# A change to a kernel

A Trainium2 kernel in raw Bass for eight cores. Each change is traced through the code before it is run; then its result is given, and at the end why.

## The inputs

From the reference program:

~~~python
kernel_name = 'mk_seq_postln_d1_jaxref_1024_c0ec82'
~~~

The reference program's inputs, by name, type and shape, before any split over the cores:

~~~text
L0_attn_resid: float32 [8, 4096, 1024]
L0_attn_W_Q: float32 [1024, 16, 64]
L0_attn_W_K: float32 [1024, 8, 64]
L0_attn_W_V: float32 [1024, 8, 64]
L0_attn_W_out: float32 [64, 16, 1024]
L0_attn_b_out: float32 [1024]
L0_ffn_wqkv: float32 [2, 1024, 1536]
L0_ffn_q_scale: float32 [2, 64]
L0_ffn_k_scale: float32 [2, 64]
L0_ffn_wo: float32 [2, 512, 1024]
L0_ffn_ln_g: float32 [2, 1024]
L0_ffn_ln_b: float32 [2, 1024]
L0_ffn_w1: float32 [2, 1024, 5460]
L0_ffn_b1: float32 [2, 5460]
L0_ffn_w2: float32 [2, 2730, 1024]
L0_ffn_b2: float32 [2, 1024]
~~~

## The kernel

This version passes the check below. Parts that the changes do not touch are left out, as marked.

~~~python
import numpy as np
import ml_dtypes
from contextlib import ExitStack
import concourse.bass as bass
import concourse.mybir as mybir
from concourse.bass_utils import run_bass_kernel_spmd
F32 = mybir.dt.float32
BF16 = mybir.dt.bfloat16
AF = mybir.ActivationFunctionType
ALU = mybir.AluOpType
T = 4096
D = 1024
NC = 8
QB = 512
NQB = T // QB
EPS = 1e-5
XW = 4160
XO = 64
NJ = 22
JW = [128] * 21 + [42]
HID = 2730
DEBUG = False
class Count:
    def __init__(self, sem):
        self.sem = sem
        self.val = 0
def p1_step_parts(b, s):
    if s < 4 * b:
        return [(s, 0, 512, 0, None)]
    if s == 4 * b:
        return [(4 * b, 0, 512, 0, 0)]
    if s == 4 * b + 1:
        return [(4 * b + 1, 128, 384, 128, 128), (4 * b + 3, 384, 128, 0, 0)]
    return [(4 * b + 2, 256, 256, 256, 256)]
def p1_first_col(b, s):
    return 256 if s == 4 * b + 2 else 0
def p1_plan():
    steps, start = [], []
    for b in range(NQB):
        start.append(len(steps))
        for p in range(8):
            for s in range(4 * b + 3):
                steps.append((b, p, s))
    start.append(len(steps))
    parts = {}
    def put(it, unit, c0=0, c1=NC):
        parts.setdefault(it, []).append((unit, c0, c1))
    def spread(its, group):
        pieces = []
        for u in group:
            n = 1 if u[0] in ("AT", "CT") else NC
            pieces += [(u, c) for c in range(n)]
        for i, (u, c) in enumerate(pieces):
            it = its[(i * len(its)) // len(pieces)]
            if u[0] in ("AT", "CT"):
                put(it, u)
            elif it in parts and parts[it][-1][0] == u and parts[it][-1][2] == c:
                parts[it][-1] = (u, parts[it][-1][1], c + 1)
            else:
                put(it, u, c, c + 1)
    for b in range(NQB):
        nxt, bef = b + 1 < NQB, b >= 1
        n = 4 * b + 3
        K = [("K", b + 1, i) for i in range(4)] if nxt else []
        V = [("V", b + 1, i) for i in range(4)] if nxt else []
# ... lines 66 to 75 stand in the diff
                put(i0, ("Q", b + 1, p - 1))
            spread(range(i0 + 1, i0 + n) if n > 3 else range(i0, i0 + n), groups[p])
    for i in range(8):
        put(start[NQB] + 6 + i // 2, ("W", NQB - 1, i))
    for i in range(4):
        put(start[NQB] + 14 + i, ("CT", NQB - 1, i))
    return steps, start, parts
def p1_outer_attention(nc, dr, ident_bf, mk):
    ctx = ExitStack()
    en = ctx.enter_context
    sems = []
    def sem(n):
        sems.append(nc.alloc_semaphore(name="p1_" + n))
        return sems[-1]
    wq_s = en(nc.sbuf_tensor("a_wq", [128, NC, D], BF16))
    wk_s = en(nc.sbuf_tensor("a_wk", [128, NC, 512], BF16))
    wv_s = en(nc.sbuf_tensor("a_wv", [128, NC, 512], BF16))
    wo_s = en(nc.sbuf_tensor("a_wo", [128, NC, D], BF16))
    bo_s = en(nc.sbuf_tensor("a_bo", [128, D], F32))
    kt = en(nc.sbuf_tensor("a_kt", [128, 4, T], BF16))
    vt = en(nc.sbuf_tensor("a_vt", [128, T // 128, 4, 192], BF16))
    qt = en(nc.sbuf_tensor("a_qt", [128, 8, 512], BF16))
    xT = en(nc.sbuf_tensor("a_xT", [128, NC, 512], BF16))
    xin = en(nc.sbuf_tensor("a_xin", [128, 2, D], BF16))
    pt = en(nc.sbuf_tensor("a_pt", [128, 4, 2, 512], BF16))
    zc = en(nc.sbuf_tensor("a_zc", [128, 2, 512], F32))
    rd = en(nc.sbuf_tensor("a_rd", [128, 512], F32))
    zt = en(nc.sbuf_tensor("a_zt", [128, 2, 8, 512], BF16))
    y = en(nc.sbuf_tensor("a_y", [128, 4, D], F32))
    yb = en(nc.sbuf_tensor("a_yb", [128, 2, D], BF16))
    xs = en(nc.sbuf_tensor("a_xs", [128, NC, 256], BF16))
    st = en(nc.sbuf_tensor("a_st", [128, 4, 12], F32))
    mv = en(nc.sbuf_tensor("a_mv", [128, 4, 4], F32))
# ... lines 109 to 115 stand in the diff
    x1_out = [sem(f"x1_out{i}") for i in range(4)]
    xt_out = sem("xt_out")
    ones_set = sem("ones_set")
    res_set = sem("res_set")
    s_done = sem("s_done")
    e_done = sem("e_done")
    pv_done = sem("pv_done")
    z_copied = sem("z_copied")
    den_ln = sem("den_ln")
    den_inv = sem("den_inv")
    zt_done = sem("zt_done")
    f_done = sem("f_done")
    f_free = sem("f_free")
    y_var = sem("y_var")
    y_ln = sem("y_ln")
    y_rstd = sem("y_rstd")
    y_norm = sem("y_norm")
    yb_set = sem("yb_set")
    v_own = sem("v_own")
    steps, start, parts = p1_plan()
    NG = len(steps)
    last_it = max(max(parts), NG + 4)
    n_st = lambda b: 4 * b + 3
    pair_last = [start[b] + (p + 1) * n_st(b) - 1 for b in range(NQB) for p in range(8)]
    pv_at = {}
# ... lines 141 to 147 stand in the diff
    w_tile_it = {}
    for it in units:
        for kind, b, i in units[it]:
            if kind == "W" and i % 2 == 1:
                w_tile_it[b, i // 2] = it
    def unit_done(kind, b, i):
        return unit_no[kind, b, i] + 1
    with nc.Block() as blk:
        @blk.gpsimd
        def _(g):
            def load_x(tile):
                if tile >= 2:
                    g.wait_ge(f_done, unit_done("AT", (tile - 2) // 4, (tile - 2) % 4))
                g.dma_start(xin[:, tile % 2, :], dr["resid"][tile * 128:(tile + 1) * 128, :]
                            ).then_inc(x_in[tile % 2], 16)
# ... lines 163 to 187 stand in the diff
            sy.dma_start(bo_s[:, :], dr["bout"]).then_inc(bo_in, 16)
            for i in range(4):
                sy.dma_start(y[:, i, :], dr["resid"][i * 128:(i + 1) * 128, :]
                             ).then_inc(xr_in[i], 16)
            def store_x1(b, i):
                t0 = (4 * b + i) * 128
                sy.wait_ge(y_norm, 4 * b + i + 1)
                sy.dma_start(dr["x1"][1 + t0:1 + t0 + 128, :], y[:, i, :]).then_inc(x1_out[i], 16)
            def store_xT(b, h):
                t0 = b * 512 + h * 256
                sy.wait_ge(f_free, unit_done("CT", b, 2 * h + 1))
                sy.dma_start(dr["xT1"][:, XO + t0:XO + t0 + 256]
                             .rearrange("(c p) j -> p c j", p=128), xs[:, :, :]
                             ).then_inc(xt_out, 16)
            for b in range(NQB):
                for i in range(3):
                    store_x1(b, i)
                store_xT(b, 0)
                store_x1(b, 3)
                for i in range(4):
                    if b + 1 < NQB:
                        t0 = (4 * (b + 1) + i) * 128
                        sy.wait_ge(x1_out[i], 16 * (b + 1))
                        sy.wait_ge(yb_set, 4 * b + i + 1)
                        sy.dma_start(y[:, i, :], dr["resid"][t0:t0 + 128, :]
                                     ).then_inc(xr_in[i], 16)
                store_xT(b, 1)
            for i in range(4):
                sy.wait_ge(x1_out[i], 16 * NQB)
            sy.wait_ge(xt_out, 32 * NQB)
        @blk.tensor
        def _(t):
            def wait_bank(n):
                if n >= 2:
                    t.wait_ge(f_free, n - 1)
            def unit(kind, b, i, c0=0, c1=NC):
                n = unit_no[kind, b, i]
                out = ps_f[n % 2]
                if c0 == 0:
                    wait_bank(n)
                if kind == "AT":
                    tile = 4 * b + i
                    t.wait_ge(x_in[tile % 2], 16 * (tile // 2 + 1))
                    for c in range(NC):
                        inst = t.transpose(out[:, :].bitcast(BF16)[:, c * 128:(c + 1) * 128],
                                           xin[:, tile % 2, c * 128:(c + 1) * 128],
                                           ident_bf[:, :])
                elif kind == "CT":
                    t.wait_ge(yb_set, 4 * b + i + 1)
                    for c in range(NC):
                        inst = t.transpose(out[:, :].bitcast(BF16)[:, c * 128:(c + 1) * 128],
                                           yb[:, i % 2, c * 128:(c + 1) * 128], ident_bf[:, :])
                elif kind == "K":
                    if c0 == 0:
                        t.wait_ge(w_in[0], 16)
                        t.wait_ge(f_free, unit_done("AT", b, 3))
                    for c in range(c0, c1):
                        inst = t.matmul(out[:, :], wk_s[:, c, i * 128:(i + 1) * 128], xT[:, c, :],
                                        start=(c == 0), stop=(c == NC - 1))
# ... lines 247 to 259 stand in the diff
                                        start=(c == 0), stop=(c == NC - 1))
                else:
                    if c0 == 0:
                        t.wait_ge(w_in[3], 64)
                        t.wait_ge(zt_done, 16 * (b + 1))
                    tile, h = i // 2, i % 2
                    for c in range(c0, c1):
                        inst = t.matmul(out[:, :], zt[:, b % 2, c, tile * 128:(tile + 1) * 128],
                                        wo_s[:, c, h * 512:(h + 1) * 512],
                                        start=(c == 0), stop=(c == NC - 1))
                if c1 == NC:
                    inst.then_inc(f_done, 1)
            def scores(g):
                b, p, s = steps[g]
                if g >= 2:
                    t.wait_ge(e_done, g - 1)
                if s == 0:
                    t.wait_ge(f_free, unit_done("Q", b, p))
                    if p == 0:
                        t.wait_ge(f_free, unit_done("K", b, 3))
                parts = p1_step_parts(b, s)
                masked = [q for q in parts if q[4] is not None]
                for n, (k, q0, w, c0, _m) in enumerate(parts):
                    for h in range(2):
                        inst = t.matmul(ps_s[g % 2][:, h, c0:c0 + w],
                                        kt[h * 64:h * 64 + 64, p // 2, k * 128:(k + 1) * 128],
                                        qt[h * 64:h * 64 + 64, p, q0:q0 + w],
                                        start=(n == 0), stop=not masked, skip_group_check=True)
                for n, (_k, _q, _w, _c, m) in enumerate(masked):
                    for h in range(2):
                        inst = t.matmul(ps_s[g % 2][:, h, m:m + 128], ident_bf[:, :], mk[:, :],
                                        start=False, stop=(n == len(masked) - 1),
                                        skip_group_check=True)
                inst.then_inc(s_done, 1)
            def values(g):
                b, p, s = steps[g]
                pi = 8 * b + p
                t.wait_ge(e_done, g + 1)
                if s == 0:
                    t.wait_ge(ones_set, 1)
                    t.wait_ge(f_free, unit_done("V", b, 3))
                    if pi >= 1:
                        t.wait_ge(z_copied, 2 * pi)
                parts = p1_step_parts(b, s)
                for n, (k, q0, w, c0, _m) in enumerate(parts):
                    for h in range(2):
                        inst = t.matmul(ps_z[h][:, q0:q0 + w],
                                        vt[:, k, p // 2, h * 64:h * 64 + 128],
                                        pt[:, g % 4, h, c0:c0 + w],
                                        start=(s == 0 and n == 0),
                                        stop=(s == n_st(b) - 1), skip_group_check=True)
                inst.then_inc(pv_done, 1)
            for u in first_units:
                unit(*u)
            for it in range(last_it + 1):
                if it < NG:
                    scores(it)
                for u, c0, c1 in parts.get(it, []):
                    unit(*u, c0, c1)
                for g in pv_at.get(it, []):
                    values(g)
        @blk.scalar
        def _(s):
            def den(pi):
                s.wait_ge(z_copied, 2 * (pi + 1))
                if pi >= 1:
                    s.wait_ge(zt_done, 2 * pi)
                s.activation(rd[0:64, :], zc[64:128, 0, :], AF.Ln).then_inc(den_ln, 1)
                s.activation(rd[64:128, :], zc[0:64, 1, :], AF.Ln).then_inc(den_ln, 1)
                s.wait_ge(den_ln, 2 * (pi + 1))
                s.activation(rd[:, :], rd[:, :], AF.Exp, scale=-1.0).then_inc(den_inv, 1)
            def rstd(b, i):
                n = 4 * b + i
                s.wait_ge(y_var, n + 1)
                s.activation(mv[:, i, 2:3], mv[:, i, 2:3], AF.Ln).then_inc(y_ln, 1)
                s.wait_ge(y_ln, n + 1)
                s.activation(mv[:, i, 3:4], mv[:, i, 2:3], AF.Exp, scale=-0.5
                             ).then_inc(y_rstd, 1)
            for it in range(last_it + 4):
                if it < NG:
# ... lines 340 to 346 left out
                for pi in range(8 * NQB):
# ... lines 348 to 353 left out
        def _(v):
            own = Count(v_own)
            def unit_out(kind, b, i):
# ... lines 357 to 359 left out
                if kind == "AT":
                    if i == 0 and b >= 1:
                        v.wait_ge(f_done, unit_done("Q", b - 1, 7))
                    v.tensor_copy(xT[:, :, i * 128:(i + 1) * 128],
                                  src[:, :].bitcast(BF16).rearrange("p (c j) -> p c j", c=NC)
                                  ).then_inc(f_free, 1)
                elif kind == "CT":
# ... lines 367 to 369 left out
                    v.tensor_copy(xs[:, :, (i % 2) * 128:(i % 2) * 128 + 128],
                                  src[:, :].bitcast(BF16).rearrange("p (c j) -> p c j", c=NC)
                                  ).then_inc(f_free, 1)
                elif kind == "K":
                    v.tensor_copy(kt[:, i, b * 512:(b + 1) * 512], src[:, :]).then_inc(f_free, 1)
                elif kind == "V":
                    v.tensor_copy(
                        bass.AP(vt, (4 * b + i) * 768,
                                [[(T // 128) * 768, 128], [192, 4], [128, 2], [1, 64]]),
                        src[:, :].rearrange("p (a e d) -> p a e d", a=4, e=2)
                    ).then_inc(f_free, 1)
                elif kind == "Q":
                    if b >= 1:
                        v.wait_ge(s_done, pair_last[8 * (b - 1) + i] + 1)
                    v.tensor_copy(qt[:, i, :], src[:, :]).then_inc(f_free, 1)
                else:
                    tile, h = i // 2, i % 2
                    v.wait_ge(res_set, 4 * b + tile + 1)
                    v.tensor_tensor(y[:, tile, h * 512:(h + 1) * 512], src[:, :],
                                    y[:, tile, h * 512:(h + 1) * 512], ALU.add
                                    ).then_inc(f_free, 1)
                    v.wait_ge(f_free, n + 1)
# ... lines 392 to 407 left out
            def z_scale(pi):
                b, p = pi // 8, pi % 8
                v.wait_ge(den_inv, pi + 1)
                if b >= 2:
                    v.wait_ge(f_done, unit_done("W", b - 2, 7))
# ... lines 413 to 416 left out
            def normalize(b, i):
# ... lines 418 to 422 left out
                if n >= 2:
                    v.wait_ge(f_done, unit_done("CT", (n - 2) // 4, (n - 2) % 4))
# ... lines 425 to 427 left out
            for it in range(last_it + 6):
                for pi in range(8 * NQB):
# ... lines 430 to 433 left out
                for pi in range(8 * NQB):
# ... lines 435 to 456 left out
def p2_plan():
    steps, start = [], []
    for tb in range(NQB):
# ... lines 460 to 465 left out
    def new_block(tb):
        return ([("QK", tb, m) for m in range(8)] + [("V", tb, i) for i in range(4)]
                + [("SS", tb, 0)] + [("IB", tb, m) for m in (0, 4, 1, 5, 2, 6, 3, 7)])
    for tb in range(NQB):
        qk = [("QK", tb + 1, m) for m in range(8)] if tb + 1 < NQB else []
        rest = new_block(tb + 1)[8:] if tb + 1 < NQB else []
        wo = [("W", tb - 1, i) for i in range(8)] if tb else []
# ... lines 473 to 479 left out
        weight = {"QK": 8, "V": 8, "SS": 8, "IB": 1, "W": 4}
# ... lines 481 to 486 left out
    for i in range(8):
        units.setdefault(start[NQB] + 5 + i // 2, []).append(("W", NQB - 1, i))
    return steps, start, units, new_block(0)
def p2_inner_attention(nc, dr, layer, x_in_d, xT_d, x_out_d, ident_bf, mk_i):
# ... lines 491 to 494 left out
    def sem(n):
        sems.append(nc.alloc_semaphore(name=f"p2{L}_{n}"))
        return sems[-1]
    sb = lambda n, shape, dt: en(nc.sbuf_tensor(f"b{L}_{n}", shape, dt))
# ... lines 499 to 513 left out
    vt = sb("vt", [128, 12, 4, 192], BF16)
# ... lines 515 to 531 left out
    ones_set = sem("ones_set")
# ... lines 533 to 554 left out
    pair_last = [start[tb] + (p + 1) * n_st(tb) - 1 for tb in range(NQB) for p in range(4)]
# ... lines 556 to 564 left out
    def unit_done(kind, tb, i):
        return unit_no[kind, tb, i] + 1
    with nc.Block() as blk:
        @blk.gpsimd
        def _(g):
# ... lines 570 to 593 left out
            g.memset(vt[:, :, :, 64:128], 1.0).then_inc(ones_set, 1)
            g.wait_ge(con_in, 48)
            for tb in range(NQB):
# ... lines 597 to 600 left out
        def _(sy):
            def load_x(tb):
                if tb >= 2:
                    sy.wait_ge(f_done, max(unit_done("V", tb - 2, 3), unit_done("QK", tb - 2, 7)))
                c0 = XO + tb * 512
                sy.dma_start(xs[:, tb % 2, 0:4, :],
                             xT_d[0:512, c0:c0 + 512].rearrange("(c p) j -> p c j", p=128)
                             ).then_inc(x_in[tb % 2], 16)
                sy.dma_start(xs[:, tb % 2, 4:8, :],
                             xT_d[512:1024, c0 - 1:c0 + 511]
                             .rearrange("(c p) j -> p c j", p=128)).then_inc(x_in[tb % 2], 16)
# ... lines 612 to 621 left out
            load_x(0)
# ... lines 623 to 626 left out
            load_x(1)
# ... lines 628 to 630 left out
            for tb in range(NQB):
                if tb >= 1:
                    for i in range(4):
                        t0 = 1 + (4 * (tb - 1) + i) * 128
                        sy.wait_ge(f_out, out_of("W", tb - 1, 2 * i + 1))
                        sy.dma_start(x_out_d[t0:t0 + 128, :], xr[:, i, :]).then_inc(x_out[i], 16)
                if tb + 2 < NQB:
                    load_x(tb + 2)
# ... lines 639 to 642 left out
            for i in range(4):
                t0 = 1 + (4 * (NQB - 1) + i) * 128
                sy.wait_ge(f_out, out_of("W", NQB - 1, 2 * i + 1))
                sy.dma_start(x_out_d[t0:t0 + 128, :], xr[:, i, :]).then_inc(x_out[i], 16)
            for i in range(4):
                sy.wait_ge(x_out[i], 16 * NQB)
        @blk.tensor
        def _(t):
            def unit(kind, tb, i):
# ... lines 652 to 659 left out
                if kind in ("QK", "V"):
# ... lines 661 to 666 left out
                elif kind == "V":
# ... lines 668 to 713 left out
            def values(g):
# ... lines 715 to 717 left out
                if s == 0:
                    t.wait_ge(ones_set, 1)
                    t.wait_ge(f_out, out_of("V", tb, 3))
                    if pi >= 1:
                        t.wait_ge(z_copied, 2 * pi)
                for n, (k, q0, w, _m, _a) in enumerate(p2_step_parts(tb, s)):
                    c0 = p2_column(tb, s, n, q0)
                    for h in range(2):
                        inst = t.matmul(ps_z[h][:, q0:q0 + w],
                                        vt[:, key_tile(tb, k), p, h * 64:h * 64 + 128],
# ... lines 728 to 740 left out
        def _(s):
            def take_qk(tb, m):
# ... lines 743 to 752 left out
                if tb >= 1:
                    s.wait_ge(f_done, unit_done("SS", tb - 1, 0))
                s.activation(sq[:, m, :], qf[:, n % 4, :], AF.Square).then_inc(sq_set, 1)
            def norm(tb):
# ... lines 757 to 760 left out
                if tb >= 1:
                    s.wait_ge(f_done, unit_done("IB", tb - 1, 7))
# ... lines 763 to 776 left out
            for it in range(last_it + 4):
# ... lines 778 to 791 left out
                for pi in range(4 * NQB):
# ... lines 793 to 795 left out
        def _(v):
            def unit_out(kind, tb, i):
# ... lines 798 to 813 left out
                if kind == "V":
                    if tb >= 2:
                        v.wait_ge(pv_done, start[tb - 1])
                    v.tensor_copy(
                        bass.AP(vt, ((4 * tb + i) % 12) * 768,
# ... lines 819 to 844 left out
            def z_scale(pi):
                tb, p = pi // 4, pi % 4
                v.wait_ge(den_inv, pi + 1)
                if tb >= 2:
                    v.wait_ge(f_done, unit_done("W", tb - 2, 7))
# ... lines 850 to 856 left out
            for it in range(last_it + 4):
                for pi in range(4 * NQB):
# ... lines 859 to 862 left out
                for pi in range(4 * NQB):
# ... lines 864 to 884 left out
def p3_inner_ffn(nc, dr, layer, x_in_d, x_out_d, xT_out_d, x1_d, out_d, ident_bf):
# ... lines 886 to 890 left out
    def sem(n):
        sems.append(nc.alloc_semaphore(name=f"p3{L}_{n}"))
        return sems[-1]
    sb = lambda n, shape, dt: en(nc.sbuf_tensor(f"c{L}_{n}", shape, dt))
# ... lines 895 to 959 left out
    def unit_done(*u):
        return unit_no[u] + 1
    with nc.Block() as blk:
        @blk.gpsimd
        def _(g):
            def load_w1(n):
                q, j, a = n // (2 * NJ), (n % (2 * NJ)) // 2, n % 2
                if n >= NW:
                    old = n - NW
                    g.wait_ge(m_done, unit_done("ga"[old % 2], old // (2 * NJ),
# ... lines 970 to 1127 left out
        def _(s):
# ... lines 1129 to 1134 left out
            def turned(kind, q, i):
# ... lines 1136 to 1138 left out
                if kind == "h":
                    s.wait_ge(con_in, 48)
                    if q >= 1:
                        s.wait_ge(m_done, unit_done("a", q - 1, NJ - 1, 1))
# ... lines 1143 to 1188 left out
        def _(v):
# ... lines 1190 to 1211 left out
            def gate(q, j, h):
# ... lines 1213 to 1215 left out
                if q >= 1 and j == 0:
                    v.wait_ge(m_done, unit_done("y", q - 1, NT - 1, 1))
# ... lines 1218 to 1279 left out
def build_program():
# ... lines 1281 to 1293 left out
    dr = {}
    dr["resid"] = given("resid", [T, D])
    dr["wq"] = given("wq", [128, NC, D])
# ... lines 1297 to 1362 left out
def kernel(**inputs):
# ... lines 1364 to 1392 left out
    shared = dict(
# ... lines 1394 to 1400 left out
        wq=chunks(f32("L0_attn_W_Q").reshape(D, D)[:, hperm]),
# ... lines 1402 to 1434 left out
~~~

## The check

Each version is built for the chip and then run in the instruction-level simulator with its race detector on. The run must end, and the outputs must be finite and agree with the reference within bounds. A version can fail by a data race, a semaphore race, a deadlock, NaN or inf, wrong values, a read of memory that it has not written, or a refusal by the build. The simulator fills memory that was never written with NaN and refuses most reads of bytes that still belong to an earlier tile.

## Change 1, to the kernel above

~~~diff
--- before.py
+++ after.py
@@ -66,10 +66,12 @@
         AT = [("AT", b + 1, i) for i in range(4)] if nxt else []
         W = [("W", b - 1, i) for i in range(8)] if bef else []
         CT = [("CT", b - 1, i) for i in range(4)] if bef else []
-        groups = [AT + K[0:2], W[0:2], W[2:4] + CT[0:1], W[4:6] + CT[1:2], W[6:8] + CT[2:3],
-                  K[2:4] + CT[3:4], V[0:2], V[2:4]]
+        groups = [AT[0:2] + V[0:2] + AT[2:4], W[0:2], W[2:4] + CT[0:1], W[4:6] + CT[1:2],
+                  W[6:8] + CT[2:3], K[0:2] + CT[3:4], K[2:4], V[2:4]]
         for p in range(8):
             i0 = start[b] + p * n + 2
+            if b == 0 and p < 6:
+                put(i0 - 1, ("Q", 0, p + 2))
             if p == 0 and bef:
                 put(i0, ("Q", b, 7))
             elif p >= 1 and nxt:
@@ -109,7 +111,7 @@
     ps_s = [en(nc.psum_tensor(f"a_pss{i}", [128, 2, 512], F32)) for i in range(2)]
     ps_z = [en(nc.psum_tensor(f"a_psz{i}", [128, 512], F32)) for i in range(2)]
     ps_f = [en(nc.psum_tensor(f"a_psf{i}", [128, 512], F32)) for i in range(2)]
-    w_in = [sem(f"w_in{i}") for i in range(4)]
+    w_in = [sem(f"w_in{i}") for i in range(5)]
     bo_in = sem("bo_in")
     x_in = [sem(f"x_in{i}") for i in range(2)]
     xr_in = [sem(f"xr_in{i}") for i in range(4)]
@@ -141,7 +143,7 @@
     for g, (b, p, s) in enumerate(steps):
         pv_at.setdefault(g + (3 if s == 0 else 2), []).append(g)
     first_units = ([("AT", 0, i) for i in range(4)] + [("K", 0, i) for i in range(4)]
-                   + [("V", 0, i) for i in range(4)] + [("Q", 0, i) for i in range(8)])
+                   + [("Q", 0, i) for i in range(2)] + [("V", 0, i) for i in range(4)])
     units = {it: [u for u, _c0, c1 in parts[it] if c1 == NC] for it in sorted(parts)}
     order = first_units + [u for it in sorted(units) for u in units[it]]
     unit_no = {u: i for i, u in enumerate(order)}
@@ -163,25 +165,26 @@
             def add_bias(b, i):
                 g.wait_ge(xr_in[i], 16 * (b + 1))
                 g.tensor_tensor(y[:, i, :], y[:, i, :], bo_s[:, :], ALU.add).then_inc(res_set, 1)
-            load_x(0)
-            load_x(1)
+            g.memset(vt[:, :, :, 64:128], 1.0).then_inc(ones_set, 1)
+            for tile in range(4):
+                load_x(tile)
             g.dma_start(wk_s[:, :, :], dr["wk"]).then_inc(w_in[0], 16)
-            g.memset(vt[:, :, :, 64:128], 1.0).then_inc(ones_set, 1)
-            load_x(2)
-            load_x(3)
+            g.dma_start(wq_s[:, :, 0:256], dr["wq"][:, :, 0:256]).then_inc(w_in[2], 16)
             g.dma_start(wv_s[:, :, :], dr["wv"]).then_inc(w_in[1], 16)
-            for c in range(0, NC, 2):
-                g.dma_start(wq_s[:, c:c + 2, :], dr["wq"][:, c:c + 2, :]).then_inc(w_in[2], 16)
+            g.dma_start(wq_s[:, :, 256:512], dr["wq"][:, :, 256:512]).then_inc(w_in[4], 16)
+            g.dma_start(wq_s[:, :, 512:D], dr["wq"][:, :, 512:D]).then_inc(w_in[4], 16)
             load_x(4)
             load_x(5)
             for c in range(0, NC, 2):
                 g.dma_start(wo_s[:, c:c + 2, :], dr["wo"][:, c:c + 2, :]).then_inc(w_in[3], 16)
             g.wait_ge(bo_in, 16)
             for b in range(NQB + 1):
+                for tile in range(4 * b + 6, min(4 * b + 8, 4 * NQB)):
+                    load_x(tile)
                 if b >= 1:
                     for i in range(4):
                         add_bias(b - 1, i)
-                for tile in range(4 * b + 6, min(4 * b + 10, 4 * NQB)):
+                for tile in range(4 * b + 8, min(4 * b + 10, 4 * NQB)):
                     load_x(tile)
         @blk.sync
         def _(sy):
@@ -247,13 +250,15 @@
                 elif kind == "V":
                     if c0 == 0:
                         t.wait_ge(w_in[1], 16)
-                        t.wait_ge(f_free, unit_done("AT", b, 3))
+                        t.wait_ge(f_free, unit_done("AT", b, i))
                     for c in range(c0, c1):
                         inst = t.matmul(out[:, :], xT[:, c, i * 128:(i + 1) * 128], wv_s[:, c, :],
                                         start=(c == 0), stop=(c == NC - 1))
                 elif kind == "Q":
                     if c0 == 0:
-                        t.wait_ge(w_in[2], 64)
+                        t.wait_ge(w_in[2], 16)
+                        if i >= 2:
+                            t.wait_ge(w_in[4], 32)
                         t.wait_ge(f_free, unit_done("AT", b, 3))
                     for c in range(c0, c1):
                         inst = t.matmul(out[:, :], wq_s[:, c, i * 128:(i + 1) * 128], xT[:, c, :],
~~~

### Trace

1. The hunks, in order.
- Plan: `groups` is reordered. Group 0 becomes `AT[0:2] + V[0:2] + AT[2:4]`, K moves to groups 5 and 6, and group 7 keeps `V[2:4]`. For block 0, `put(i0 - 1, ("Q", 0, p + 2))` is added for p < 6.
- Semaphores: `w_in` grows from 4 to 5.
- `first_units`: only Q 0 and 1 remain, now ahead of V. This renumbers `unit_no`, and with it the `ps_f` banks.
- gpsimd: the memset of `vt` comes first, four x tiles are loaded next, wq is split by columns over `w_in[2]` and `w_in[4]`, and `load_x` of tiles 4b+6 and 4b+7 precedes `add_bias`.
- tensor: V waits for `AT` i instead of 3. Q waits `w_in[2]` 16, and from i = 2 also `w_in[4]` 32.

2. Where do the plan's units land in block 0? There n = 4*0+3 = 3 and start[0] = 0, so i0 = 3p+2. The new line puts Q(0,p+2) at 3p+1: Q(0,2) at 1, Q(0,3) at 4, Q(0,4) at 7, Q(0,5) at 10, Q(0,6) at 13, Q(0,7) at 16. The consumer is `scores` with s = 0 for pair p+2, at g = 3(p+2) = 3p+6. Each Q is therefore issued five iterations before its scores, so the scores side is served in program order.

3. Group 0 of block 0, spread over its = 2, 3, 4 because n is not above 3. There are 20 pieces: AT(1,0), AT(1,1), eight of V(1,0), eight of V(1,1), AT(1,2), AT(1,3). With index (i*3)//20, pieces 0-6 go to it 2, 7-13 to it 3, 14-19 to it 4. So it 2 holds AT(1,0), AT(1,1) and V(1,0) c 0-4; it 3 holds V(1,0) c 5-7 and V(1,1) c 0-3; it 4 holds V(1,1) c 4-7, AT(1,2), AT(1,3), and then Q(0,3), put by the p = 1 trip after the spread. No unit is split around another, so bank order follows number order here.

4. Numbers from `order`. `first_units`: AT 0-3, K 4-7, Q(0,0) 8, Q(0,1) 9, V 10-13. Then Q(0,2) is 14, AT(1,0) 15, AT(1,1) 16, V(1,0) 17, V(1,1) 18, AT(1,2) 19, AT(1,3) 20, Q(0,3) 21, Q(1,0) at it 5 is 22, Q(0,4) 23, Q(1,1) 24, Q(0,5) 25, Q(1,2) 26, Q(0,6) 27, Q(1,3) 28, Q(0,7) at it 16 is 29. Groups 1 to 4 are empty for b = 0, since W and CT need `bef`.

5. `xT` is one buffer, [128, NC, 512], with no second slot. Q(0,2) to Q(0,7) still read block 0's values from it, while AT(1,0) at it 2 has block 1's values copied over it. Does anything stop that overwrite? On the vector engine `if i == 0 and b >= 1:` leads to `v.wait_ge(f_done, unit_done("Q", b - 1, 7))`. For AT(1,0) this is `unit_done("Q", 0, 7)` = 30. The overwrite is therefore ordered, and there is no race on `xT`.

6. That wait opens another question: can `f_done` reach 30 while the vector engine stands at it? `f_done` rises by one per unit, on the tensor queue, at `inst.then_inc(f_done, 1)`. Follow the tensor queue from it 2.
- AT(1,0), n = 15: `wait_bank` asks f_free >= 14, met by the copies of units 0 to 13; `x_in[0]` for tile 4 comes from `load_x(4)`. It completes and f_done = 16.
- AT(1,1), n = 16: f_free >= 15, met by the copy of Q(0,2). It completes and f_done = 17.
- V(1,0), n = 17: `wait_bank` asks f_free >= 16, and `t.wait_ge(f_free, unit_done("AT", b, i))` also asks 16 (AT(1,0) + 1).

The 16th increment of `f_free` is the copy of AT(1,0), the very instruction behind the vector's wait for f_done >= 30. The tensor engine halts with f_done at 17. Q(0,7) lies at it 16 on the same queue, fourteen iterations later.

7. Can another route raise either semaphore? `f_free` comes from `unit_out`'s copies and adds on the vector queue, and the printed counts tie each to its unit number, with n+1 awaited by consumers. The Trainium skill's PSUM page states that VectorE's queue is strict FIFO, so no later copy passes the waiting one. On the tensor side the skill's TensorE page allows only LDWEIGHTS to be pulled ahead; matmuls stay in program order, so Q(0,7) cannot pass V(1,0). Lines 357-359 and the vector's outer loop are left out, but the printed wait stands inside the AT branch, and the copy of AT(1,0) must follow it.

8. Does the same ring appear for later blocks? For b = 1, n = 7 and start[1] = 24. Q(1,7) is put at i0 = 26 and group 0 spreads over 27 to 32, so AT(2,0) follows Q(1,7). The vector's wait is for a unit already issued there. The ring belongs to block 0 alone, where the new `put` places Q(0,7) at p = 5, after group 0.

9. Remaining places. wq split: Q 0 and 1 read columns 0-255, covered by the single DMA on `w_in[2]` (16). Q 2-7 read columns 256-1023, covered by two DMAs on `w_in[4]`, waited for at 32, the full total, so no partial count can satisfy it. The slices are DMAs on the gpsimd queue into SBUF and are legal.

10. gpsimd order: `load_x(2)` and `load_x(3)` wait for AT(0,0) and AT(0,1), which need only tiles 0 and 1 and the identity, not wk. Tiles 4 and 5 wait for AT(0,2) and AT(0,3), whose bank waits need only vector copies. Tiles 6 and 7 wait for f_done 16 and 17, both reached by step 6. The moved loads add no earlier cycle. V(0,i) reads only columns i*128 to i*128+127 of `xT`, written by AT(0,i), which its new wait covers. The memset keeps its increment of `ones_set` before any `values`.

11. Weighing. The loads, the wq split and the V wait close. The one fault is the ring of step 6: vector waits for f_done >= 30 before freeing AT(1,0), and tensor waits for f_free >= 16 before it can go on to Q(0,7). It depends on no timing, so it is met on every schedule, early in block 0, before any x1 row is stored. The forecast is a deadlock.

Verdict before the run: it deadlocks (chance of passing: 3 in 100).

### Result

The version deadlocked.

~~~text
DeadlockException: Deadlock detected!
simulate(): machine quiescent with 5 timeline(s) still parked — deadlock:
  Core 0: DVE waits for PE, PE waits for DVE.
  Core 0: DVE is stuck at I-14581 (EventSemaphore, just before kernel.py:368): p1_f_done (Sem129) is 17 and must be >= 30. PE I-635 (Matmult, kernel.py:255) would add 1, but comes 16 instructions after I-619, where PE is stuck; 238 more instructions would add to it.
  Core 0: PE is stuck at I-619 (EventSemaphore, just before kernel.py:255): p1_f_free (Sem130) is 15 and must be >= 16. DVE I-14582 (TensorCopy, kernel.py:368) would add 1, but comes 1 instruction after I-14581, where DVE is stuck; 240 more instructions would add to it.
  Core 0: SP is stuck at I-233 (EventSemaphore, just before kernel.py:198): p1_y_norm (Sem134) is 0 and must be >= 1. DVE I-14742 (TensorScalarPtr, kernel.py:425) would add 1, but comes 161 instructions after I-14581, where DVE is stuck; 31 more instructions would add to it.
  Core 0: PL is stuck at I-114 (EventSemaphore, just before kernel.py:163): p1_f_done (Sem129) is 17 and must be >= 20. PE I-635 (Matmult, kernel.py:255) would add 1, but comes 16 instructions after I-619, where PE is stuck; 238 more instructions would add to it.
  Core 0: ACT is stuck at I-10783 (EventSemaphore, just before kernel.py:350): p1_s_done (Sem122) is 3 and must be >= 4. PE I-632 (Matmult, kernel.py:295) would add 1, but comes 13 instructions after I-619, where PE is stuck; 1084 more instructions would add to it.
~~~

## Trying a fix

Step 6 found this ring. DVE stands at p1_f_done 17 of 30 before the AT(1,0) copy, and PE at p1_f_free 15 of 16 before V(1,0). Q(0,2) to Q(0,7) must precede AT(1,0) at iteration 2, since xT has one slot; relaxing the vector wait would create a race.

~~~diff
--- before.py
+++ after.py
@@ -72,5 +72,5 @@
             i0 = start[b] + p * n + 2
             if b == 0 and p < 6:
-                put(i0 - 1, ("Q", 0, p + 2))
+                put(p // 3, ("Q", 0, p + 2))
             if p == 0 and bef:
                 put(i0, ("Q", b, 7))
~~~

Q(0,2) to Q(0,4) fall at iteration 0 and Q(0,5) to Q(0,7) at iteration 1, as units 14 to 19. AT(1,0) becomes unit 20, so its copy waits for f_done 20, which is reached before it. Q still precedes its scores, and w_in[4] is filled without needing these units. The new risk is the left-out vector loop, which likely visits iteration 0 as the tensor loop does, and any fault hidden in the moved loads; both look small. Chance of passing: 90 in 100.

The patched version passed the check.

The run confirms that the ring is gone and that the left-out vector loop takes units at iterations 0 and 1, which the forecast had guessed; the patched version was not run on a chip. The patch cures the fault by plan order and leaves every wait in place. It gives up the spread of Q(0,2) to Q(0,7) over iterations 1 to 16. The end of `first_units`, after V, would be another place. The try's "must precede AT(1,0)" is slightly too strict: Q(0,7) alone could also be the unit straight after AT(1,0), because the bank wait of that unit does not count the AT(1,0) copy. The wq split was not tested alone.

## Why change 1 failed

The deciding rule is in the code. A copy into the single `xT` slot follows `v.wait_ge(f_done, unit_done("Q", b - 1, 7))`, so the last Q unit of a block has to stand on the tensor queue ahead of any unit that needs that copy.

In the first kernel all eight block 0 Q units were in `first_units`, ahead of every AT(1,i).

A chip would hang too (not run): the waits are in the program, and the Trainium skill's hang page lists unsatisfiable semaphore waits as a cause.

The trace in hindsight. Step 6 decided it, resting on steps 4 and 5, and these steps hold. Step 7 named lines 357-359 as left out. The result settles that doubt, since I-14582, the copy, directly follows the stuck wait I-14581. Step 10's claim that the loads of tiles 6 and 7 do not block also holds, as PL is stuck at >= 20, which is the wait of tile 8. The clean closings of the wq split and the V wait agree with the patched version, which keeps both and passes.

To carry over. When units are moved later in an in-order queue, recompute the unit number in every wait that names them, and check that no increment that the waiting engine makes after its wait is needed ahead of the moved units on that same queue.
